# A change to a kernel

A Trainium2 kernel in raw Bass. Each change is traced through the code before it is run; then its result is given, and at the end why.

## The inputs

From the reference program:

~~~python
kernel_name = 'mk_recurrent_d2_jaxref_r4_4bec4d'
~~~

The reference program's inputs, by name, type and shape:

~~~text
L0_attn_out: float32 [4, 1024, 256]
L0_attn_W_write: float32 [256, 256]
L0_attn_W_read: float32 [256, 256]
L0_attn_W_alpha: float32 [2, 256]
L0_attn_W_beta: float32 [2, 256]
L0_attn_A_log: float32 [2]
L0_attn_dt_bias: float32 [2]
L0_ffn_Wr1: float32 [256, 64]
L0_ffn_br1: float32 [64]
L0_ffn_Wr2: float32 [64, 8]
L0_ffn_br2: float32 [8]
L0_ffn_Ws1: float32 [256, 1024]
L0_ffn_bs1: float32 [1024]
L0_ffn_Ws2: float32 [1024, 256]
L0_ffn_bs2: float32 [256]
L0_ffn_We1: float32 [8, 256, 1024]
L0_ffn_be1: float32 [8, 1024]
L0_ffn_We2: float32 [8, 1024, 256]
L0_ffn_be2: float32 [8, 256]
L1_attn_in_proj_w: float32 [1024, 256]
L1_attn_conv_w: float32 [512, 1, 4]
L1_attn_conv_b: float32 [512]
L1_attn_x_proj_w: float32 [48, 512]
L1_attn_dt_proj_w: float32 [512, 16]
L1_attn_dt_proj_b: float32 [512]
L1_attn_A_log: float32 [512, 16]
L1_attn_D_skip: float32 [512]
L1_attn_out_proj_w: float32 [256, 512]
L1_ffn_w1_w: float32 [1024, 256]
L1_ffn_w1_s: float32 [1024]
L1_ffn_w2_w: float32 [1024, 256]
L1_ffn_w2_s: float32 [1024]
L1_ffn_h1_w: float32 [1024, 1024]
L1_ffn_h1_s: float32 [1024]
L1_ffn_h2_w: float32 [1024, 1024]
L1_ffn_h2_s: float32 [1024]
L1_ffn_w3_w: float32 [256, 1024]
L1_ffn_w3_s: float32 [256]
~~~

## The kernel

This version passes the check below. Parts that the changes do not touch are left out, as marked.

~~~python
from contextlib import ExitStack
import concourse.bass as bass
from concourse import mybir
F32 = mybir.dt.float32
U32 = mybir.dt.uint32
I32 = mybir.dt.int32
FR = mybir.dt.float32r
ALU = mybir.AluOpType
ACT = mybir.ActivationFunctionType
AX = mybir.AxisListType
P = 128
B, T, D = 4, 1024, 256
NT = B * T // P
NB = B * T // 512
NSEQ = T // P
NCH = 22
NU = 23
class Count:
    def __init__(self, sem, steps, base=0):
        self.sem, self.place, self.n = sem, {s: base + i + 1 for i, s in enumerate(steps)}, len(steps)
        assert len(self.place) == self.n
    def at(self, name, rnd=0):
        return self.sem, rnd * self.n + self.place[name]
def program(nc, x, wwT, wrT, alog0, dtb0, wh1, br1, wr2, br2, w1a, b1a, w2a, b2a,
            inT, convw, convb, xpT, dpT, dpb, alog1, dsk, opT,
            fch, f1s, f2s, g1s, g2s, f3s, out):
    with ExitStack() as ctx:
        sem = lambda n: ctx.enter_context(nc.semaphore(n))
        pb = [ctx.enter_context(nc.psum_tensor(f"pb{i}", [P, 512], F32)) for i in range(8)]
        base = (nc.sbuf_base + 31) // 32 * 32
        at = [base]
        def sbt(name, shape, dt=F32):
            n = 4
            for k in shape[1:]:
                n *= k
            t = nc.alloc_sbuf_tensor_at(name, shape, dt, offset=at[0])
            at[0] = (at[0] + n + 31) // 32 * 32
            assert at[0] <= nc.sbuf_usable_end, (name, at[0])
            return t
        ident = sbt("ident", [P, P])
        flag = sbt("flag", [1, 8], I32)
        low_end = at[0]
        utri = sbt("utri", [P, P])
        ones = sbt("ones", [P, P])
        bnst = sbt("bnst", [P, 8, 6])
        mv = sbt("mv", [P, NT, 2])
        rstd = sbt("rstd", [P, NT])
        eid = sbt("eid", [1, 24], I32)
        zt = sbt("zt", [P, D])
        p1 = sbt("p1", [P, NT])
# ... lines 51 to 56 stand in the diff
        XS = sbt("XS", [P, NT, D])
        x2d = nc.dram_tensor("x2d", [P, NT, D], F32, kind="Internal").ap()
        xrow = nc.dram_tensor("xrow", [P, NT, D], F32, kind="Internal").ap()
        xg = nc.dram_tensor("xg", [NU * 512, D], F32, kind="Internal").ap()
        yg = nc.dram_tensor("yg", [NU * 512, D], F32, kind="Internal").ap()
        sd = nc.dram_tensor("sd", [P, NT, D], F32, kind="Internal").ap()
        xnd = nc.dram_tensor("xnd", [NB, P, 2, 512], F32, kind="Internal").ap()
        bcd = nc.dram_tensor("bcd", [NB, 32, 512], F32, kind="Internal").ap()
        fhd = nc.dram_tensor("fhd", [NCH, P, 1024], F32, kind="Internal").ap()
        fld = nc.dram_tensor("fld", [NCH, P, 1024], F32, kind="Internal").ap()
        s_stage = sem("s_stage")
        def meet(e, k):
            e.drain().then_inc(s_stage, 1)
            e.wait_ge(s_stage, 5 * k)
        wv = sbt("wv", [P, 2, D])
        wr = sbt("wr", [P, 2, D])
        wh = sbt("wh", [P, 2, 68])
        al = sbt("al", [P, 4])
        RKT = sbt("RKT", [P, 2, 2, B, P + 1])
        mask = sbt("mask", [P, 7, P])
        sq = sbt("sq", [P, P])
        rn = sbt("rn", [P, NT, 2])
        sm = {k: sbt("sm_" + k, [P, NT, 2]) for k in ("e", "beta", "nbeta", "g", "ab", "l", "cum", "ec", "bec", "tl", "tail", "ced")}
        S = sbt("S", [P, 2, B, P])
        nm = ["rk", "ez", "rkdT", "wk", "vsc", "E", "ET", "Ea", "M", "MT", "Dm", "DT", "Pm", "iT", "vn", "vnt"]
        TB = [{k: sbt(f"{k}{h}", [P, 4, P]) for k in nm} for h in range(2)]
        OT = [sbt(f"OT{h}", [P, 4, P]) for h in range(2)]
        craw = sbt("craw", [P, 1024])
        chi = sbt("chi", [P, 1024], FR)
        clo = sbt("clo", [P, 1024], FR)
        cnt = sbt("cnt", [P, NCH])
# ... lines 88 to 113 left out
        at[0] = bot
        WB = [[sbt("W1h0", [P, 2, 1024], FR), sbt("W1l0", [P, 2, 1024], FR), sbt("W2h0", [P, 8, D], FR), sbt("W2l0", [P, 8, D], FR)]]
        assert at[0] <= bot + 32768
        first = []
        for m in range(2):
            at[0] = bot + 16384 * m + 8192
            first.append(sbt(f"first{m}", [P, 2048]))
        fview = [first[m][:].rearrange("p (k e) -> p k e", k=(2, 8)[m]) for m in range(2)]
        at[0] = a_end
# ... lines 123 to 141 left out
        class Chunks:
            def __init__(self, sem, first, steps):
# ... lines 144 to 147 left out
                assert len(self.place) == len(seq)
            def at(self, name, n):
                return self.sem, self.place[name, n]
        order = ["kq", "P1", "t1", "D1", "v", "P2", "t2", "D2", "wkT", "P3", "t3", "D3", "wkS", "P4", "t4", "D4",
                 "P5", "t5", "D5", "P6", "t6", "T6", "vn", "rkT'", "z'", "o", "kk'", "S", "MT'"]
        g_pe = [Chunks(sem(f"g_pe{h}"), ["rkT", "z", "kk", "MT"], order) for h in range(2)]
# ... lines 154 to 163 left out
        for h in range(2):
            us = [(k, 0) for k in ("rkT", "z", "kk", "MT")]
            for m in range(NSEQ):
                us += [(k.rstrip("'"), m + k.endswith("'")) for k in order[:-1] + ["y", "MT'"] if m + k.endswith("'") < NSEQ]
            if h == 0:
                us.insert(us.index(("D4", CNT)) + 1, ("cnt", CNT))
            uses.append(us)
            turn.append({k: i for i, k in enumerate(us)})
# ... lines 172 to 189 left out
        def bc(ap, n, h):
            return ap[:, n:NT:8, h:h + 1].to_broadcast([P, 4, P])
# ... lines 192 to 202 left out
        bcn = lambda ap, f=8: ap[:].rearrange("p (n a) -> p n a", a=1).to_broadcast([P, NT, f])
# ... lines 204 to 208 left out
        def sp_a(e):
# ... lines 210 to 231 left out
            for n in range(NSEQ):
# ... lines 233 to 246 left out
                for q in range(3 * n, min(3 * n + 3, NCH)):
                    e.wait_ge(s_chi, q + 1)
                    e.dma_start(fhd[q], chi[:].bitcast(F32)).then_inc(s_cst, 16)
# ... lines 250 to 254 left out
                    for u in range(3 * q, min(3 * q + 3, NU)):
                        e.dma_start(xg[u * 512:(u + 1) * 512, :].rearrange("(a p) d -> p a d", p=P),
                                    zt[:].rearrange("p (a m) -> p a m", a=1).to_broadcast([P, 4, D])).then_inc(s_xgz, 16)
# ... lines 258 to 352 left out
        def dve_a(e):
# ... lines 354 to 394 left out
            e.tensor_tensor(gt[:], lgt[:, :, 0:8], r2b[:].rearrange("p (a f) -> p a f", a=1).to_broadcast([P, NT, 8]), ALU.add).then_inc(R, 1)
# ... lines 396 to 412 left out
            m0 = mask[:, 0:1, :].to_broadcast([P, 4, P])
            idb = ident[:].rearrange("p (a m) -> p a m", a=1).to_broadcast([P, 4, P])
# ... lines 415 to 442 left out
            def route(q):
                R = r_dve.sem
                iob = io[:].rearrange("p (a f) -> p a f", a=1).to_broadcast([P, NT, 8])
# ... lines 446 to 460 left out
                elif q == 6:
# ... lines 462 to 465 left out
                    e.tensor_tensor(m1[:], idf[:, :, 0:1].to_broadcast([P, NT, 8]), iob, ALU.is_equal).then_inc(R, 1)
                    e.tensor_tensor(m2[:], idf[:, :, 1:2].to_broadcast([P, NT, 8]), iob, ALU.is_equal).then_inc(R, 1)
# ... lines 468 to 491 left out
                elif q == 10:
# ... lines 493 to 501 left out
                    e.scalar_tensor_tensor(out=pos[:], in0=uc[:].rearrange("p (a f) -> p a f", a=1).to_broadcast([P, NT, 8]),
# ... lines 503 to 524 left out
            for n in range(NSEQ):
# ... lines 526 to 532 left out
                for l in range(1, 7):
                    for h in range(2):
                        W = TB[h]
                        e.wait_ge(*g_pe[h].at(f"P{l}", n))
                        e.tensor_tensor(W["Pm"][:], four(gbank(f"P{l}", n, h)), mask[:, l:l + 1, :].to_broadcast([P, 4, P]), ALU.mult).then_inc(g_dve[h].sem, 1)
# ... lines 538 to 713 left out
        def pe_a(e):
# ... lines 715 to 730 left out
            def z(n):
                for h in range(2):
                    bk = gbank("z", n, h)
                    e.wait_ge(*gfree("z", n, h))
                    for b in range(4):
                        t = e.matmul(bk[:, b * P:(b + 1) * P], sm["g"][:, n + 8 * b, h:h + 1].to_broadcast([P, P]), utri[:], start=True, stop=True)
# ... lines 737 to 867 left out
        at[0] = bot + 32768
        WB.append([sbt("W1h1", [P, 2, 1024], FR), sbt("W1l1", [P, 2, 1024], FR), sbt("W2h1", [P, 8, D], FR), sbt("W2l1", [P, 8, D], FR)])
# ... lines 870 to 874 left out
        HH = [(sbt(f"HH{i}", [P, 512], FR), sbt(f"HL{i}", [P, 512], FR)) for i in range(4)]
        XTH = [sbt(f"XTH{i}", [P, 2, 512], FR) for i in range(2)]
        XTL = [sbt(f"XTL{i}", [P, 2, 512], FR) for i in range(2)]
        TM.append(sbt("TM1", [P, 4, D]))
        BU.append(sbt("BU1", [P, 8]))
        B2U.append(sbt("B2U1", [P, 1, D]))
# ... lines 881 to 885 left out
        for i in range(2):
            if i:
                close_at = at[0]
                ACC[1] = sbt("ACC1", [P, 4, D])
            xr.append((sbt(f"xr{i}", [P, 4, D]), sbt(f"sr{i}", [P, 4, D])))
            xo.append(sbt(f"xo{i}", [P, 4, D]))
            xt.append(sbt(f"xt{i}", [P, 2, 512]))
        close_end = at[0]
# ... lines 894 to 897 left out
        s_split, s_trn, s_xth, s_xtl, s_yoc = (sem(n) for n in ("s_split", "s_trn", "s_xth", "s_xtl", "s_yoc"))
# ... lines 899 to 920 left out
        wkeys = list(wuse)
# ... lines 922 to 942 left out
        def sp_units(e):
# ... lines 944 to 947 left out
            for u in range(1, NUN + 3):
# ... lines 949 to 951 left out
                        v = bass.ds(e.snap(rsx, min_val=1, max_val=8), 1)
                    else:
                        v = slice(0, 1)
                    if u >= 2:
                        e.wait_ge(s_split, 4 * (u - 1))
                    e.dma_start(rview[0], w1a[v].rearrange("a (k p) e -> p (a k) e", p=P)).then_inc(s_w1, 16)
                    e.dma_start(rview[1], w2a[v].rearrange("a (k p) e -> p (a k) e", p=P)).then_inc(s_w2, 16)
                if u + 1 < NUN:
                    e.wait_ge(s_trn, 2 * u)
                    unit_rows(u + 1)
                if u <= NU:
                    if u >= 2:
                        e.wait_ge(s_hf, 8 * (u - 1))
                    e.dma_start(BU[u % 2][:], b1a[:, v, :].rearrange("p a i -> p (a i)")).then_inc(s_bu[u % 2], 16)
                    if u >= 2:
                        e.wait_ge(s_yoc, 2 * (u - 1))
                    e.dma_start(B2U[u % 2][:], b2a[:, v, :]).then_inc(s_b2u[u % 2], 16)
                if 2 <= u < NU + 2:
                    e.wait_ge(s_yoc, 2 * (u - 1))
                    e.dma_start(yg[(u - 2) * 512:(u - 1) * 512, :].rearrange("(a p) d -> p a d", p=P), YO[u % 2][:]).then_inc(s_yo[u % 2], 16)
                k = u - NU
                if 0 <= k < NB:
                    if k >= 2:
                        e.wait_ge(f_x2, k - 1)
                    e.dma_start(xr[k % 2][0][:], xv[:, 4 * k:4 * k + 4, :]).then_inc(s_xr[k % 2], 16)
                    e.dma_start(xr[k % 2][1][:], sd[:, 4 * k:4 * k + 4, :]).then_inc(s_xr[k % 2], 16)
                if u == NU + 2:
                    sp_front(e, "weights")
                k = u - NU - 2
                if 0 <= k < NB - 1:
# ... lines 982 to 994 stand in the diff
        def pool_units(e):
            e.wait_ge(s_yo[0], 16 * len(range(0, NU, 2)))
            e.wait_ge(s_yo[1], 16 * len(range(1, NU, 2)))
            for n in range(NT):
                i, m = n % NG, n - NG
                if m >= 0:
                    e.wait_ge(f_add, 8 * (m // 4) + 4 + m % 4 + 1)
                e.indirect_dma_start(GA[i][0][:], None, yg[:, :], off(sl1, n)).then_inc(s_ga[n // 4 % 3], 16)
                e.indirect_dma_start(GA[i][1][:], None, yg[:, :], off(sl2, n)).then_inc(s_ga[n // 4 % 3], 16)
                if n == 15:
                    pool_front(e)
            pool_c(e, [("sp", 0, 0), ("sp", 0, 1)])
        def silu(e, k):
            e.wait_ge(s_yoc, 2 * (NU + k) + 2)
            e.activation(ACC[k % 3][:], ACC[k % 3][:], ACT.Silu).then_inc(f_silu, 1)
        def root(e, k):
            e.wait_ge(f_var, k + 1)
            e.activation(rstd[:, 4 * k:4 * k + 4], rstd[:, 4 * k:4 * k + 4], ACT.Sqrt).then_inc(f_std, 1)
        def closed(e, k, c):
            e.wait_ge(f_tp, 2 * k + c + 1)
            if k >= 2:
                e.wait_ge(s_xnd[k % 2], 16 * (k // 2))
            e.activation(xt[k % 2][:, c, :], xbank(k, c)[:], ACT.Copy).then_inc(f_xt, 1)
        def act_units(e):
            def rows_high(u, c):
                e.wait_ge(s_trn, 2 * u + c + 1)
                if u >= 2:
                    e.wait_ge(s_h, 8 * (u - 1))
                e.activation(XTH[u % 2][:, c, :], wbank("t", u, c)[:], ACT.Copy).then_inc(s_xth, 1)
            for c in range(2):
                rows_high(0, c)
            for q in range(len(steps)):
                u, it = steps[q]
                i = u % 2 if u < NU else NU % 2
                e.wait_ge(s_h, q + 1)
                if q >= 2:
                    e.wait_ge(s_hl, q - 1)
                if it == 0:
                    e.wait_ge(s_bu[i], 16 * (min(u, NU) // 2 + 1))
                e.activation(HF[q % 2][:], wbank("h", q)[:], ACT.Silu, bias=BU[i][:, it:it + 1]).then_inc(s_hf, 1)
                if q >= 4:
                    e.wait_ge(s_ob, q - 3)
                e.wait_ge(s_hf, q + 1)
                e.activation(HH[q % 4][0][:], HF[q % 2][:], ACT.Copy).then_inc(s_hh, 1)
                for kind, k, c in turned_halves(q):
                    rows_high(k, c) if kind == "t" else closed(e, k, c)
                k = u - NU - 1
                if 0 <= k < NB - 1 and it == 2:
                    silu(e, k)
# ... lines 1044 to 1052 stand in the diff
            e.wait_ge(s_xr[k % 2], 32 * (k // 2 + 1))
            e.tensor_tensor(A[:], A[:], xr[k % 2][1][:], ALU.mult).then_inc(f_mul, 1)
            e.wait_ge(f_mul, k + 1)
            e.tensor_tensor(A[:], A[:], xr[k % 2][0][:], ALU.add).then_inc(f_x2, 1)
        def moments2(e, k):
            A = ACC[k % 3]
            e.wait_ge(f_x2, k + 1)
            for j in range(4):
                e.bn_stats(bnst[:, (4 * k + j) % 8, :], A[:, j, :]).then_inc(f_bn, 1)
            e.wait_ge(f_bn, 8 * k + 4)
            for j in range(4):
                e.bn_aggr(mv[:, 4 * k + j, :], bnst[:, (4 * k + j) % 8, :]).then_inc(f_bn, 1)
            e.wait_ge(f_bn, 8 * k + 8)
            e.tensor_scalar(rstd[:, 4 * k:4 * k + 4], mv[:, 4 * k:4 * k + 4, 1], 1e-5, None, ALU.add).then_inc(f_var, 1)
        def normal(e, k):
            e.wait_ge(f_std, k + 1)
            e.reciprocal(rstd[:, 4 * k:4 * k + 4], rstd[:, 4 * k:4 * k + 4]).then_inc(f_rec, 1)
            e.wait_ge(f_rec, k + 1)
            if k >= 2:
                e.wait_ge(f_tp, 2 * k - 2)
            for j in range(4):
                n = 4 * k + j
                e.tensor_scalar(xo[k % 2][:, j, :], ACC[k % 3][:, j, :], mv[:, n, 0:1], rstd[:, n:n + 1], ALU.subtract, ALU.mult).then_inc(f_nrm, 1)
        def dve_units(e):
            def out(u):
                e.wait_ge(s_ob, 8 * (u + 1))
                if u < NU:
                    e.wait_ge(s_b2u[u % 2], 16 * (u // 2 + 1))
                    if u >= 2:
                        e.wait_ge(s_yo[u % 2], 16 * (u // 2))
                else:
                    e.wait_ge(f_add, 8 * (u - NU) + 8)
                for b2 in range(2):
                    sl = slice(2 * b2, 2 * b2 + 2)
                    to = YO[u % 2][:, sl, :] if u < NU else ACC[(u - NU) % 3][:, sl, :]
                    more = B2U[u % 2][:].to_broadcast([P, 2, D]) if u < NU else to
                    e.tensor_tensor(to, obank(u)[b2][:].rearrange("p (a m) -> p a m", a=2), more, ALU.add).then_inc(s_yoc, 1)
# ... lines 1090 to 1159 left out
        def pe_units(e):
            def rows_turned(u, c):
# ... lines 1162 to 1166 left out
                t.then_inc(s_trn, 1)
            for c in range(2):
                rows_turned(0, c)
            for q in range(len(steps) + LAG):
# ... lines 1171 to 1178 left out
                    bk = wbank("h", q)
                    await_bank(e, "h", q)
                    c_ = slice(it * P, (it + 1) * P)
                    n = 0
                    for wt_, xt_ in ((W1h, xh_), (W1h, xl_), (W1l, xh_)):
                        for k in range(2):
                            t = e.matmul(bk[:], wt_[:, k, c_], xt_[k], start=(n == 0), stop=(n == 5))
                            n += 1
                    t.then_inc(s_h, 1)
                for kind, k, c in turned_halves(q):
                    rows_turned(k, c) if kind == "t" else closed_turned(e, k, c)
                pe_c(e, front_pe.get(divmod(q, 8), ()))
                if q >= LAG:
                    q0 = q - LAG
                    u, it = steps[q0]
                    ob = obank(u)
                    W2h, W2l = WB[wslot(u)][2:4]
                    hh, hl = HH[q0 % 4]
                    if it == 0:
                        if u >= 2:
                            e.wait_ge(s_yoc, 2 * (u - 1))
                        if 1 <= u <= NU:
                            e.wait_ge(s_split, 4 * u)
                    e.wait_ge(s_hl, q0 + 1)
                    for b2 in range(2):
                        for j in range(2):
                            c_ = slice((2 * b2 + j) * P, (2 * b2 + j + 1) * P)
                            for m, (ht, wt_) in enumerate(((hh, W2h), (hl, W2h), (hh, W2l))):
                                t = e.matmul(ob[b2][:, j * D:(j + 1) * D], ht[:, c_], wt_[:, it, :],
                                             start=(it == 0 and j == 0 and m == 0), stop=(it == 7 and m == 2), skip_group_check=True)
                    t.then_inc(s_ob, 1)
            for c in range(2):
# ... lines 1211 to 1218 stand in the diff
        cw = sbt("cw", [P, 4, 4])
        cb = sbt("cb", [P, 4])
        xp = sbt("xp", [P, 4, 48])
        dp = sbt("dp", [64, 512])
        al1 = sbt("al1", [P, 4, 16])
        dk = sbt("dk", [P, 4])
        xc = [sbt(f"xc{i}", [P, 515]) for i in range(2)]
        hist = sbt("hist", [P, 4, 3])
        zer = sbt("zer", [P, 3])
        xs = [sbt("xs0", [P, 4, 512])]
        xd = sbt("xd", [64, 512])
        XB = sbt("XB", [P, 2, 512])
        fs = [sbt(f"fs{i}", [P, 8]) for i in range(4)]
        f3b = sbt("f3b", [P, D])
        fsh = sbt("fsh", [P, 8])
        fs2 = sbt("fs2", [P, 8])
        hs = sbt("hs", [P, 64])
        assert at[0] <= bot + 32768
        at[0] = bot + 32768
        xs.append(sbt("xs1", [P, 4, 512]))
        zg = sbt("zg", [P, 4, 512])
        UU = [sbt(f"UU{i}", [P, 2, 512]) for i in range(4)]
        assert at[0] <= free_rows
# ... lines 1242 to 1260 stand in the diff
        s_al, s_neg, s_fsh, s_zer, s_lo, s_lr = (sem(n) for n in ("s_al", "s_neg", "s_fsh", "s_zer", "s_lo", "s_lr"))
        su = [(p, s) for p in range(2) for s in range(16)]
        q_in, q_xp, q_dt, q_z, q_op = (Count(sem("q_" + n), list(range(k))) for n, k in (("in", 4), ("xp", 1), ("dt", 4), ("z", 4), ("op", 2)))
        q_y = Count(sem("q_y"), su)
        c_si, c_xd, c_tz = (Count(sem("c_" + n), list(range(k))) for n, k in (("si", 4), ("xd", 1), ("tz", 4)))
        c_in = Count(sem("c_in"), [f"{n}{i}" for i in range(4) for n in ("pre", "x", "hist")])
        c_sp = Count(sem("c_sp"), [f"{n}{i}" for i in range(4) for n in ("ab", "ex", "ln")])
        c_sp0 = Count(c_sp.sem, [*[f"{n}{i}" for n in ("ab", "ex", "ln") for i in (0, 1)], *[f"{n}{i}" for i in (2, 3) for n in ("ab", "ex", "ln")]])
        c_a = Count(sem("c_a"), [(p, s, c) for p, s in su for c in range(2)])
        c_hs = Count(sem("c_hs"), [(p, s, c) for p, s in su for c in range(2)])
        v_cv = Count(sem("v_cv"), [(i, k) for i in range(4) for k in range(4)])
        v_sp, v_z, v_y, v_op = (Count(sem("v_" + n), list(range(k))) for n, k in (("sp", 4), ("z", 4), ("y", 4), ("op", 2)))
        p_dx = Count(sem("p_dx"), list(range(4)))
        v_sc = Count(sem("v_sc"), [(p, s, c) for p, s in su for c in range(2)])
        v_mu = Count(sem("v_mu"), [(p, s, c) for p, s in su for c in range(2)])
        p_u = Count(sem("p_u"), su)
        p_yg, p_add = Count(sem("p_yg"), [0, 1]), Count(sem("p_add"), [0])
        f_pe = Count(sem("f_pe"), [*[f"f{it}.{m}" for it in range(8) for m in range(2)], *[f"h{m}.{it}" for m in range(2) for it in range(8)], "o0", "o1"])
        f_act = Count(sem("f_act"), ["xh", "th0", *[n for it in range(7) for n in (f"th{it + 1}", f"hh{it}")], "hh7",
                                     *[f"{n}{m}.{it}" for m in range(2) for j in range(4) for n in ("ge", "hh") for it in (2 * j, 2 * j + 1)], "si0", "si1"])
        f_dve = Count(sem("f_dve"), ["xl", *[f"{n}{it}" for it in range(8) for n in ("st", "su")], "sc0", "sc1"])
        f_pool = Count(sem("f_pool"), [*[f"hl{it}" for it in range(8)], *[f"hl{m}.{it}" for m in range(2) for it in range(8)]])
        AFTER = {}
        for half, s, kind, q, ahead in (
                (0, 0, "yd", 1, -1), (0, 3, "op", 0, -1), (0, 4, "od", 0, -1),
                (0, 1, "dt", 2, 0), (0, 2, "da", 2, 0), (0, 3, "sp", 2, 0), (0, 4, "dt", 3, 0), (0, 5, "da", 3, 0), (0, 6, "sp", 3, 0),
                *[(0, 7 + 2 * c + d, k, c, 0) for c in range(4) for d, k in enumerate(("z", "zz"))],
                (1, 0, "yd", 0, 0), *[(1, c + 2 * d, k, c, 1) for c in range(4) for d, k in enumerate(("in", "cv"))],
                (1, 6, "si", 0, 1), (1, 7, "xp", 0, 1),
                *[(1, 8 + 2 * c + d, k, c, 1) for c in range(2) for d, k in ((0, "dt"), (1, "da"), (2, "sp"))]):
            AFTER.setdefault((half, s), []).insert(99 if kind in ("op", "dt", "z", "in", "xp") else 0, (kind, q, ahead))
        COST = {"yd": 1.5, "od": 1.4, "da": 0.0, "sp": 0.7, "zz": 0.8, "cv": 2.8}
        def scan_pieces():
            for blk in range(NB):
                for k, (p, s) in enumerate(su):
                    yield ("u", blk, k), HS
                    for kind, q, ahead in AFTER.get((p, s), ()):
                        if 0 <= blk + ahead < NB:
                            yield (kind, blk + ahead, q), COST.get(kind, 0.0)
                    if s == 15:
# ... lines 1301 to 1310 stand in the diff
                    if i:
                        yield ("fh", blk, i - 1), 0.0
                    for kind in CLOSE[i] if blk == 0 else ():
                        yield (kind, 0, 0), 0.0
                yield ("fh", blk, 7), 1.0
                for i in range(16):
                    yield ("h", blk, i), HH_
                    if i % 2:
                        yield ("hl", blk, i - 1), 0.0
                for i in range(2):
                    yield ("o", blk, i), HO
                yield ("fin", blk, 0), 0.0
        BANKS = {"f": 2, "h": 1, "o": 2, "in": 1, "xp": 1, "dt": 1, "z": 1, "op": 2, "cx": 2}
        def merged():
            total = [sum(c for _, c in g()) for g in (scan_pieces, gate_pieces)]
            todo = [list(scan_pieces()), list(gate_pieces())]
            speed, at_, nxt = (1.0, (total[0] - FSHIFT) / total[1]), [0.0, 0.0], [0, 0]
            emptied, done = [], set()
            def empties(kind, blk, i):
                after = {"f": ("fd", blk, i), "h": ("h", blk, i | 1), "o": ("fin", blk, 0), "in": ("in", blk, i), "xp": ("xp", blk, i),
                         "dt": ("sp", blk, i), "z": ("zz", blk, i), "op": ("od", blk, i), "cx": ("cc", 0, 0)}
                return [after[kind]] * (0 if kind == "o" and i else BANKS[kind])
            while nxt[0] < len(todo[0]) or nxt[1] < len(todo[1]):
                for m in sorted((0, 1), key=lambda v: at_[v] if nxt[v] < len(todo[v]) else 1e9):
                    piece, cost = todo[m][nxt[m]]
                    mine = empties(*piece) if piece[0] in BANKS else []
                    have = emptied + mine
                    if all(have[k - 3] in done or have[k - 3] == piece for k in range(max(3, len(emptied)), len(have))):
                        break
                else:
                    raise AssertionError([todo[v][nxt[v]] for v in (0, 1) if nxt[v] < len(todo[v])] + emptied[-4:])
                emptied += mine
                done.add(piece)
# ... lines 1344 to 1350 stand in the diff
                for m in range(2):
                    wuse2["f", blk, i, m] = len(wuse2)
                tuse["f", blk, i] = len(tuse)
            if kind == "h":
                wuse2["h", blk, i] = len(wuse2)
                tuse["h", blk, i] = len(tuse)
            if (kind == "o" and i == 0) or kind in ("op", "cx"):
                for b2 in range(2):
                    wuse2[kind, blk, b2] = len(wuse2)
            if kind in ("in", "xp", "dt", "z"):
                wuse2[kind, blk, i] = len(wuse2)
        wkeys2, tkeys = list(wuse2), list(tuse)
        def wk(*key):
            return pb[5 + wuse2[key] % 3] if key in wuse2 else wbank(*key)
        def wkfree(*key):
            if key in wuse:
                return bank_free(*key)
            if wuse2[key] < 3:
                return s_wf, 80
            was, blk, i, *m = wkeys2[wuse2[key] - 3]
            if was == "f":
                return f_dve.at(f"st{i}" if m[0] == 0 else f"su{i}", blk)
            if was == "h":
                return f_act.at(f"ge{i // 8}.{i % 8}", blk)
            if was == "in":
                return c_in.at(f"hist{i}", blk)
            if was == "xp":
                return c_xd.at(0, blk)
            if was == "dt":
                return v_sp.at(i, blk)
            if was == "z":
# ... lines 1382 to 1384 left out
            return v_op.at(i, blk) if was == "op" else f_dve.at(f"sc{i}", blk)
        def ttile(*key):
            return tg[tuse[key] % 3]
        def tfree(*key):
            if tuse[key] < 3:
                return s_wf, 80
            was, blk, i = tkeys[tuse[key] - 3]
            return f_pool.at(f"hl{i}" if was == "f" else f"hl{i // 8}.{i % 8}", blk)
        def ha(blk, k):
            return HA[(3 * blk + k) % 2]
        def hafree(blk, k):
            if k == 2:
                return f_pe.at("h0.7", blk)
            return f_pe.at(("h1.7", "o1")[k], blk - 1)
        def chunk_done(n):
            blk, k = n // NCH, n % NCH
            return f_pe.at(f"f{2 * k + 1}.1" if k < 4 else f"h{(k - 4) // 8}.{(k - 4) % 8}" if k < 20 else f"o{k - 20}", blk)
        def abank(n, c):
            return pb[(2 * n + c) % 3]
        def afree(n, c):
            k = 2 * n + c - 3
            return v_mu.at((*su[k // 2 % 32], k % 2), k // 64)
        def ubuf(n):
            return UU[n % 4]
        rpe = nc.tensor.alloc_register("general")
        rsp = nc.sync.alloc_register("general")
        def sp_front(e, step):
            if step == "weights":
                e.wait_ge(s_ob, 8 * NU)
                e.wait_ge(s_split, 4 * NU)
                for o_, i_ in ((iw[:], inT.rearrange("(k p) e -> p k e", p=P)), (cw[:], convw), (cb[:], convb),
                               (xp[:], xpT.rearrange("(k p) e -> p k e", p=P)), (dp[32:48, :], dpT), (dp[48:49, :], dpb), (al1[:], alog1),
                               (dk[:], dsk)):
                    e.dma_start(o_, i_).then_inc(s_wc, 16)
                for o_, i_ in zip(fs, (f1s, f2s, g1s, g2s)):
                    e.dma_start(o_[:], i_).then_inc(s_wf, 16)
                e.dma_start(f3b[:], f3s.partition_broadcast(P)).then_inc(s_wf, 16)
            elif step == "rows":
                e.wait_ge(s_xnd[0], 16)
                e.dma_start(XB[:], xnd[0]).then_inc(s_xb, 16)
            else:
                e.wait_ge(s_yo[0], 16 * len(range(0, NU, 2)))
                e.wait_ge(s_yo[1], 16 * len(range(1, NU, 2)))
# ... lines 1428 to 1440 stand in the diff
                with e.If_ne(rsp, 0):
                    if n:
                        e.wait_ge(s_lr, n)
                    e.dma_start(WL[:].bitcast(F32), fld[n % NCH]).then_inc(s_lo, 16)
            def high(n):
# ... lines 1446 to 1460 stand in the diff
                    e.wait_ge(*c_xd.at(0, blk))
                    e.dma_start(bcd[blk], xd[0:32, :]).then_inc(s_bcd, 16)
                elif kind == "u":
                    n = blk * 32 + i
                    if i == 28:
                        e.wait_ge(s_bcd, 16 * min(blk + 2, NB))
# ... lines 1467 to 1473 stand in the diff
                        e.wait_ge(*f_dve.at("xl", blk))
                        e.dma_start(XB[:], xnd[blk + 1]).then_inc(s_xb, 16)
                elif kind == "cr":
                    e.wait_ge(f_x2, NB)
                    e.dma_start(x2d[:, 4 * NB - 4:4 * NB, :], ACC[(NB - 1) % 3][:]).then_inc(s_x2, 16)
                elif kind == "cc":
                    e.wait_ge(f_xt, 2 * NB)
                    e.dma_start(xnd[NB - 1], xt[1][:]).then_inc(s_xnd[1], 16)
                    e.wait_ge(s_x2, 16 * NB)
                    e.wait_ge(s_xnd[1], 64)
                elif kind == "y" and i == 1:
                    if blk:
                        e.wait_ge(s_out, 16 * blk)
                    e.dma_start(X2a[:], x2d[:, blk * 4:blk * 4 + 4, :]).then_inc(s_x2l, 16)
                elif kind == "f":
                    n = blk * NCH + i // 2
                    if i % 2 == 0:
                        low(n)
                    else:
                        high(n)
                elif kind in ("h", "o"):
                    n = blk * NCH + (4 if kind == "h" else 20) + i
                    low(n)
                    high(n)
                elif kind == "od":
                    e.wait_ge(*p_add.at(0, blk))
                    e.dma_start(out.rearrange("b (n p) d -> p (b n) d", p=P)[:, blk * 4:blk * 4 + 4, :], X2a[:]).then_inc(s_out, 16)
            e.wait_ge(s_out, 16 * NB)
        def pool_front(e):
            e.wait_ge(s_ob, 8 * NU)
# ... lines 1504 to 1506 left out
        def pool_c(e, pieces):
            for kind, blk, i in pieces:
                if kind == "u":
                    for n in range(blk * 32 + i + 2 if blk or i else 0, min(blk * 32 + i + 3, NB * 32)):
                        p, s = su[n % 32]
# ... lines 1512 to 1514 left out
                        if n >= 4:
                            e.wait_ge(*q_y.at(su[(n - 4) % 32], (n - 4) // 32))
                        e.tensor_tensor(ubuf(n)[:], dx[:, 2 * p:2 * p + 2, :],
                                        BB[n % 4][:].rearrange("p (a m) -> p a m", a=1).to_broadcast([P, 2, 512]), ALU.mult).then_inc(p_u.sem, 1)
# ... lines 1519 to 1528 left out
                elif kind == "od":
                    e.wait_ge(*v_op.at(1, blk))
                    e.wait_ge(s_x2l, 16 * (blk + 1))
                    e.tensor_tensor(X2a[:], X2a[:], GG[:], ALU.add).then_inc(p_add.sem, 1)
# ... lines 1533 to 1551 left out
        def dve_c(e, pieces):
            for kind, blk, i in pieces:
# ... lines 1554 to 1575 left out
                elif kind == "u":
                    p, s = su[i]
# ... lines 1578 to 1580 left out
                    for c in range(2):
# ... lines 1582 to 1589 left out
                        if c == 0:
                            e.wait_ge(s_cl[n % 3], 16 * (n // 3 + 1))
                        e.wait_ge(*v_sc.at((p, s, c), blk))
                        e.tensor_tensor(uu[:, c, :], abank(n, c)[:], CC[n % 3][:], ALU.mult).then_inc(v_mu.sem, 1)
# ... lines 1594 to 1605 left out
                elif kind == "od":
                    for b2 in range(2):
                        e.wait_ge(*q_op.at(b2, blk))
                        e.wait_ge(*f_act.at(f"si{b2}", blk))
                        e.tensor_tensor(GG[:, 2 * b2:2 * b2 + 2, :], wk("op", blk, b2)[:].rearrange("p (a m) -> p a m", a=2),
                                        GG[:, 2 * b2:2 * b2 + 2, :], ALU.mult).then_inc(v_op.sem, 1)
                elif kind == "split":
# ... lines 1613 to 1624 left out
                elif kind == "fin":
# ... lines 1626 to 1628 left out
                    sc = f3b[:].rearrange("p (a m) -> p a m", a=1).to_broadcast([P, 2, D])
                    for b2 in range(2):
                        e.tensor_tensor(GG[:, 2 * b2:2 * b2 + 2, :], wk("o", blk, b2)[:].rearrange("p (a m) -> p a m", a=2), sc, ALU.mult).then_inc(f_dve.sem, 1)
        def act_steps(e):
            for i in range(2):
                e.wait_ge(*q_dt.at(i, 0))
                if i == 0:
                    e.wait_ge(s_split, 4 * NU)
                e.activation(dt[:, i, :], wk("dt", 0, i)[:], ACT.Abs).then_inc(c_sp.sem, 1)
            e.wait_ge(s_wc, 16 * 8)
            e.activation(al1[:], al1[:], ACT.Exp).then_inc(s_al, 1)
            for i in range(2):
                e.wait_ge(*c_sp0.at(f"ab{i}"))
                e.activation(dt[:, i, :], dt[:, i, :], ACT.Exp, scale=-1.0).then_inc(c_sp.sem, 1)
            for i in range(2):
                e.wait_ge(*c_sp0.at(f"ex{i}"))
                e.activation(dt[:, i, :], dt[:, i, :], ACT.Ln, bias=1.0).then_inc(c_sp.sem, 1)
        def act_c(e, pieces):
            for kind, blk, i in pieces:
# ... lines 1648 to 1692 left out
                elif kind == "u":
                    if blk == 0 and i == 0:
                        e.wait_ge(s_neg, 1)
                    for n in range(blk * 32 + i + 1 if blk or i else 0, min(blk * 32 + i + 2, NB * 32)):
                        p, s = su[n % 32]
                        if s == 0:
                            e.wait_ge(*v_sp.at(2 * p + 1, n // 32))
                        for c in range(2):
                            k = 2 * n + c - 3
                            if k >= 0:
                                e.wait_ge(*afree(n, c))
                                if k // 64 % 2 == 0:
                                    e.activation(hs[:, k % 64:k % 64 + 1], abank(n, c)[:, 511:512], ACT.Copy).then_inc(c_hs.sem, 1)
                                    e.wait_ge(*c_hs.at((*su[k // 2 % 32], k % 2), k // 128))
                            e.activation(abank(n, c)[:], dt[:, 2 * p + c, :], ACT.Exp, scale=al1[:, 2 * p + c, s:s + 1]).then_inc(c_a.sem, 1)
                elif kind == "split":
# ... lines 1709 to 1719 left out
                elif kind == "fh":
# ... lines 1721 to 1724 left out
                    e.wait_ge(*f_dve.at(f"su{i}", blk))
# ... lines 1726 to 1744 left out
                elif kind == "fin":
                    for b2 in range(2):
                        g2 = GG[:, 2 * b2:2 * b2 + 2, :]
                        e.wait_ge(*f_dve.at(f"sc{b2}", blk))
                        e.activation(g2, g2, ACT.Silu).then_inc(f_act.sem, 1)
        def pe_c(e, pieces):
# ... lines 1751 to 1757 left out
            def add_up(n):
                blk, (p, s) = n // 32, su[n % 32]
                for c in range(2):
                    e.wait_ge(*v_mu.at((p, s, c), blk))
# ... lines 1762 to 1765 left out
            for kind, blk, i in pieces:
# ... lines 1767 to 1814 left out
                elif kind == "f":
                    n = blk * NCH + i // 2
                    if i % 2 == 0:
                        e.wait_ge(s_wh[n % 4], 16 * (n // 4 + 1))
                    for m in range(2):
# ... lines 1820 to 1824 left out
                        for q, (c_, xh_, xl_) in enumerate(pairs):
                            e.matmul(bk[:], WH[n % 4][:, c_], xh_, start=(q == 0), stop=False)
# ... lines 1827 to 1829 left out
                        for q, (c_, xh_, xl_) in enumerate(pairs):
                            t = e.matmul(bk[:], WH[n % 4][:, c_], xl_, start=False, stop=(q == 1))
                        t.then_inc(f_pe.sem, 1)
                elif kind == "h":
# ... lines 1834 to 1837 left out
                    e.wait_ge(s_wh[n % 4], 16 * (n // 4 + 1))
                    e.wait_ge(*wkfree("h", blk, i))
                    pairs = [(slice(k * P, (k + 1) * P), hh[:, k, :], hl[:, k, :]) for k in range(8)]
                    for k, (c_, xh_, xl_) in enumerate(pairs):
                        if it == 0:
                            e.wait_ge(*f_act.at(f"hh{k}" if m == 0 else f"hh0.{k}", blk))
                        e.matmul(bk[:], WH[n % 4][:, c_], xh_, start=(k == 0), stop=False)
                    low(n, bk, pairs, True)
                    for k, (c_, xh_, xl_) in enumerate(pairs):
                        if it == 0:
                            e.wait_ge(*f_pool.at(f"hl{k}" if m == 0 else f"hl0.{k}", blk))
                        t = e.matmul(bk[:], WH[n % 4][:, c_], xl_, start=False, stop=(k == 7))
                    t.then_inc(f_pe.sem, 1)
                elif kind == "o":
# ... lines 1852 to 1854 left out
                    e.wait_ge(s_wh[n % 4], 16 * (n // 4 + 1))
# ... lines 1856 to 1859 left out
                    for part, ht, wt in ((0, hh, WH[n % 4]), (1, hh, WL), (2, hl, WH[n % 4])):
# ... lines 1861 to 1884 left out
        def _(e):
# ... lines 1886 to 1890 left out
            pe_c(e, order)
        @block.vector
        def _(e):
# ... lines 1894 to 1897 left out
            dve_c(e, order)
        @block.scalar
        def _(e):
# ... lines 1901 to 1904 left out
            act_c(e, order)
        @block.gpsimd
        def _(e):
# ... lines 1908 to 1911 left out
            pool_c(e, order)
def ffn_chunks(I, c):
# ... lines 1914 to 1918 left out
    for q in range(4):
        out.append([w[k, 2 * q + j] for j in range(2) for w in (w1, w2) for k in range(2)])
    for w in (h1, h2):
        for it in range(8):
            out.append([w[k, it] for k in range(8)])
    for q in range(2):
        out.append([w3[4 * q + k, e] for k in range(4) for e in range(2)])
# ... lines 1926 to 1967 left out
~~~

## The check

Each version is built for the chip and then run in the instruction-level simulator with its race detector on. The run must end, and the outputs must be finite and agree with the reference within bounds. A version can fail by a data race, a semaphore race, a deadlock, NaN or inf, wrong values, a read of memory that it has not written, or a refusal by the build. The simulator fills memory that was never written with NaN and refuses most reads of bytes that still belong to an earlier tile. The race detector takes semaphore waits and drains, with what follows from them, as order. Queue order serves between TensorE's matmuls and transposes, except in the row-tile case below; on another engine it does not order a compute instruction's write after an earlier compute instruction's read, whatever the distance. It also counts as data races, when nothing orders them, two engines on one PSUM bank and 32-partition quadrant, reads included; two matmuls from different row tiles of one tiling mode into one bank and quadrant; and two Pool instructions in which different Q7 cores both read or both write the same 16 partitions, the cores being counted from each operand's start partition. A wait on an engine's compute instruction covers its earlier compute instructions. Most reads of SBUF or PSUM bytes last written under another tensor's name are refused, padding included.

## Change 1, to the kernel above

~~~diff
--- before.py
+++ after.py
@@ -51,6 +51,7 @@
         p2 = sbt("p2", [P, NT])
         sl1 = sbt("sl1", [P, NT], U32)
         sl2 = sbt("sl2", [P, NT], U32)
+        tm0_at = at[0]
         TM, BU, B2U = [sbt("TM0", [P, 4, D])], [sbt("BU0", [P, 8])], [sbt("B2U0", [P, 1, D])]
         bot = at[0]
         XNT = sbt("XNT", [P, 2, NT * P])
@@ -982,13 +983,13 @@
                     e.wait_ge(f_x2, k + 1)
                     e.dma_start(x2d[:, 4 * k:4 * k + 4, :], ACC[k % 3][:]).then_inc(s_x2, 16)
                 k = u - NU - 3
+                if k == NB - 2:
+                    sp_front(e, "spread")
                 if 0 <= k < NB - 1:
                     e.wait_ge(f_xt, 2 * k + 2)
                     e.dma_start(xnd[k], xt[k % 2][:]).then_inc(s_xnd[k % 2], 16)
                     if k == 0:
                         sp_front(e, "rows")
-                    if k == NB - 2:
-                        sp_front(e, "spread")
             e.wait_ge(s_x2, 16 * (NB - 1))
             e.wait_ge(s_xnd[0], 64)
             e.wait_ge(s_xnd[1], 48)
@@ -1044,9 +1045,9 @@
                 if 0 <= k < NB - 1 and it == 5:
                     root(e, k)
                 act_c(e, front_act.get((u, it), ()))
+            act_steps(e)
             for c in range(2):
                 closed(e, NB - 2, c)
-            act_steps(e)
         def residual(e, k):
             A = ACC[k % 3]
             e.wait_ge(f_silu, k + 1)
@@ -1211,8 +1212,9 @@
                 closed_turned(e, NB - 2, c)
         HS, HF_, HH_, HO, FSHIFT = 4.0, 4.2, 6.6, 7.6, 4.0
         at[0] = low_end
-        X2a = sbt("X2a", [P, 4, D])
-        GG = sbt("GG", [P, 4, D])
+        tg = [sbt("tg0", [P, 512])]
+        at[0] = tm0_at
+        WH = [sbt("WH0", [P, 1024], FR)]
         assert at[0] <= bot
         at[0] = bot
         iw = sbt("iw", [P, 2, 1024])
@@ -1242,19 +1244,21 @@
         at[0] = free_rows
         dt = sbt("dt", [P, 4, 512])
         dx = sbt("dx", [P, 4, 512])
-        BB = [sbt(f"BB{i}", [P, 512]) for i in range(4)]
+        BB = [sbt(f"BB{i}", [P, 512]) for i in range(3)]
+        CC = [sbt("CC0", [P, 512])]
         assert at[0] <= free_end
-        CC = [sbt(f"CC{i}", [P, 512]) for i in range(3)]
+        BB.append(sbt("BB3", [P, 512]))
+        CC += [sbt(f"CC{i}", [P, 512]) for i in (1, 2)]
+        X2a = sbt("X2a", [P, 4, D])
+        GG = sbt("GG", [P, 4, D])
         XBh = sbt("XBh", [P, 2, 512], FR)
         XBl = sbt("XBl", [P, 2, 512], FR)
         ow = sbt("ow", [P, 4, D])
         HA = [(sbt(f"HAh{i}", [P, 8, 512], FR), sbt(f"HAl{i}", [P, 8, 512], FR)) for i in range(1)]
-        WH = [sbt(f"WH{i}", [P, 1024], FR) for i in range(4)]
+        WH += [sbt(f"WH{i}", [P, 1024], FR) for i in (1, 2, 3)]
         WL = sbt("WL", [P, 1024], FR)
-        tg = [sbt(f"tg{i}", [P, 512]) for i in range(3)]
-        assert at[0] <= close_at
-        at[0] = close_end - 32768
-        assert at[0] <= close_at
+        tg += [sbt(f"tg{i}", [P, 512]) for i in (1, 2)]
+        assert at[0] <= close_at and at[0] + 32768 >= close_end
         HA.append((sbt("HAh1", [P, 8, 512], FR), sbt("HAl1", [P, 8, 512], FR)))
         s_wc, s_wf, s_bcd, s_x2l, s_out, s_xb = (sem(n) for n in ("s_wc", "s_wf", "s_bcd", "s_x2l", "s_out", "s_xb"))
         s_bl, s_cl, s_wh = [sem(f"s_bl{i}") for i in range(4)], [sem(f"s_cl{i}") for i in range(3)], [sem(f"s_wh{i}") for i in range(4)]
@@ -1301,10 +1305,12 @@
                         yield ("y", blk, p), 0.0
             for kind, q in (("yd", 1), ("op", 0), ("od", 0)):
                 yield (kind, NB - 1, q), 1.6
+        FIRST = [("split", 0, 0)]
         CLOSE = [(), ("cs",), ("cr",), ("cq",), ("cn",), ("cx", "cc"), (), ()]
         def gate_pieces():
             for blk in range(NB):
-                yield ("split", blk, 0), 1.0
+                if blk:
+                    yield ("split", blk, 0), 1.0
                 for i in range(8):
                     yield ("f", blk, i), HF_
                     yield ("fd", blk, i), 0.0
@@ -1344,7 +1350,7 @@
                 nxt[m] += 1
                 at_[m] += cost * speed[m]
                 yield piece
-        order = list(merged())
+        order = FIRST + list(merged())
         wuse2, tuse = {}, {}
         for kind, blk, i in order:
             if kind == "f":
@@ -1428,13 +1434,21 @@
                 e.wait_ge(*c_xd.at(0, 0))
                 e.dma_start(bcd[0], xd[0:32, :]).then_inc(s_bcd, 16)
                 e.wait_ge(s_bcd, 16)
-                for n in range(4):
+                for n in range(3):
                     spread_b(e, n)
+                spread_c(e, 0)
+                e.wait_ge(s_trn, 2 * (NU + NB))
+                e.dma_start(WH[0][:].bitcast(F32), fhd[0]).then_inc(s_wh[0], 16)
         def spread_b(e, n):
             blk, (p, s) = n // 32, su[n % 32]
             if n >= 4:
                 e.wait_ge(*p_u.at(su[(n - 4) % 32], (n - 4) // 32))
             e.dma_start(BB[n % 4][:], bcd[blk, s:s + 1, :].to_broadcast([P, 512])).then_inc(s_bl[n % 4], 16)
+        def spread_c(e, n):
+            blk, (p, s) = n // 32, su[n % 32]
+            if n >= 3:
+                e.wait_ge(*v_mu.at((*su[(n - 3) % 32], 1), (n - 3) // 32))
+            e.dma_start(CC[n % 3][:], bcd[blk, 16 + s:17 + s, :].to_broadcast([P, 512])).then_inc(s_cl[n % 3], 16)
         def sp_c(e):
             e.reg_load(rsp, flag[0:1, 0:1])
             def low(n):
@@ -1446,15 +1460,10 @@
                 if n + 4 < NB * NCH:
                     e.wait_ge(*chunk_done(n))
                     e.dma_start(WH[n % 4][:].bitcast(F32), fhd[(n + 4) % NCH]).then_inc(s_wh[n % 4], 16)
-            def spread_c(n):
-                blk, (p, s) = n // 32, su[n % 32]
-                if n >= 3:
-                    e.wait_ge(*v_mu.at((*su[(n - 3) % 32], 1), (n - 3) // 32))
-                e.dma_start(CC[n % 3][:], bcd[blk, 16 + s:17 + s, :].to_broadcast([P, 512])).then_inc(s_cl[n % 3], 16)
-            for n in range(4):
+            spread_b(e, 3)
+            spread_c(e, 1)
+            for n in (1, 2, 3):
                 e.dma_start(WH[n][:].bitcast(F32), fhd[n]).then_inc(s_wh[n], 16)
-                if n < 2:
-                    spread_c(n)
             e.dma_start(ow[:], opT.rearrange("(k p) e -> p k e", p=P)).then_inc(s_wc, 16)
             for kind, blk, i in order:
                 if kind == "xp":
@@ -1467,7 +1476,7 @@
                     if n + 4 < NB * 32:
                         spread_b(e, n + 4)
                     if n + 2 < NB * 32:
-                        spread_c(n + 2)
+                        spread_c(e, n + 2)
                     if i == 14 and blk + 1 < NB:
                         e.wait_ge(*q_z.at(3, blk))
                         e.wait_ge(*f_act.at("xh", blk))
~~~

### Trace

1. Hunks in order.
- `tm0_at` records the address where TM0 starts.
- sp_units: `sp_front(e, "spread")` moves ahead of the `xnd[6]` store (NB = 8, so k = 6).
- act_units: `act_steps(e)` moves ahead of the two `closed(e, NB - 2, c)`.
- Layout: X2a and GG leave `low_end`. tg0 goes to `low_end`, and WH0 goes to `tm0_at`.
- Upper layout: BB3, CC0, X2a, GG, XBh, XBl, ow, HA0, WH1..3, WL, tg1 and tg2 shift, and HA1 now follows tg2 directly.
- gate_pieces: `("split", 0, 0)` becomes FIRST, before everything in `order`.
- "spread": BB0..2, CC0 and WH0 load early. sp_c then issues BB3, CC1 and WH1..3. `spread_c` takes `e`.

2. WH0 over TM0. TM0 is 4*256*4 = 4096 bytes, and WH0 is 1024*4 = 4096 bytes at the same address. `assert at[0] <= bot` holds, since BU0 (32) and B2U0 (1024) still lie below `bot`. Can the load overtake a transpose that reads TM0? The load waits for `s_trn` at 2*(23+8) = 62. rows_turned increments once per (u, c), and silu's `s_yoc` wait of 2*(NU+k)+2 shows one unit per closing block, so there are 31 units and 62 is the final count. The last TM0 reader is covered by that line.

3. Early BB and CC loads. BB0..2 and CC0 occupy the four 2048-byte places that BB0..3 held before, so the range up to `free_end` is unchanged. CC0 is read behind `s_cl[0]` at 16, and its source `bcd[0]` sits behind `s_bcd` at 16. BB3 is issued in sp_c on `s_bl[3]`, once. WH0 gets one increment on `s_wh[0]`, and WH1..3 one each. The counts agree with the waits `16 * (n // 4 + 1)`.

4. Reordered SP and ACT. SP at u = 32 now waits for `c_xd` before the xnd[6] store. ACT runs act_steps before closed(6). act_steps waits for q_dt, s_split at 92 and s_wc at 128. The weights were issued at u = 25 on SP, so s_wc does not depend on the moved block. Does q_dt need a bank that closed(6) frees? The lines that place dt in front_pe are left out, so this stays undecided. No printed line closes a cycle.

5. Space. X2a and GG add 8192 bytes above, while WH0 and tg0 remove 4096 + 2048, so the run up to tg2 grows by 2048. The start of HA1 must lie at or above `close_end - 32768` and at or below `close_at`. The distance from close_at to close_end is ACC1 4096 + xr1 and sr1 8192 + xo1 4096 + xt1 4096 = 20480, so a window of 12288 bytes exists. The absolute total cannot be formed from the printed lines.

6. tg0 over the low region. Offsets from `low_end`: utri 0..512, ones 512..1024, bnst (8*6*4 = 192) 1024..1216, mv (32*2*4 = 256) 1216..1472, rstd (128) 1472..1600, eid (96) 1600..1696, zt from 1696. tg0 is 512*4 = 2048 bytes, 0..2048. It therefore covers all of bnst, mv and rstd. Are those dead when tg0 is first used?

7. Last users of bnst, mv and rstd. In act_units both silu and root stop at `k < NB - 1`, so block 7 is closed inside `order`: `CLOSE = [(), ("cs",), ("cr",), ("cq",), ("cn",), ("cx", "cc"), (), ()]`. SP's "cr" waits for `f_x2` at NB, so the residual of block 7 belongs to this stretch. The bodies for the other engines are left out, but the helpers are printed. moments2(7) writes bnst slots 28%8..31%8 = 4..7 (bytes 1120..1216), mv[28..31] (1440..1472) and rstd[28..31] (1584..1600). root(7) rewrites rstd, and normal(7) reads mv and rstd.

8. Users of tg0. `ttile` gives tg[tuse % 3]: f0 takes tg0, f1 tg1, f2 tg2, f3 tg0. `tfree` returns `f_pool.at("hl0")` for f3, so Pool's hl0 is the last user of the f0 tile. The piece order for block 0 is f0 fd0, f1 fd1 fh0 cs, f2 fd2 fh1 cr, f3 fd3 fh2 cq, f4 fd4 fh3 cn. The tile is thus alive from f0 through fh0, and again from f3 through fh3. Closing block 7 falls among these pieces.

9. Does anything order DVE's bnst/mv/rstd writes of block 7 against hl0? moments2 waits for f_x2 and f_bn, and residual waits for f_silu, s_xr and f_mul. None of these comes from f_pool. ACT's silu follows its own work and is not shown to wait for Pool. The bn_stats writes therefore overlap bytes of tg0 that Pool's hl0 may still be reading, with no printed order between the two.

10. Second use. f3's tile needs hl0 and its matmuls. Those matmuls need banks freed by earlier st/su results, which do not cover the later DVE statistics. The tile for f3 is filled at f3, before cq and cn. If moments come first, f3's tile overwrites mv and rstd before root and normal read them. If moments come after, they overwrite columns of a live tile. Either way two different tiles are live in the same bytes. Before the change low_end held X2a, first loaded at `kind == "y" and i == 1`, at the end of block 0's scan and behind the close.

11. FIRST. The split of block 0 moves ahead of all merged pieces. It has no BANKS entry and no tuse entry, so it takes no bank and no tile itself. XBh and XBl are written from XB, loaded at "rows" behind `s_xnd[0]`. Nothing printed breaks here.

12. Ranking. The overlap of tg0 with bnst, mv and rstd is present on every schedule. The accesses met first are tile accesses of tg0 (hl0, or the fill for f3) against DVE's statistics writes, unordered across engines, which is a data race. A read of rstd or mv after tg0 replaced them, a stale-tile read, comes later at root or normal. The dt bank question and the upper space total remain smaller, unresolved risks. The forecast is a data race.

Verdict before the run: it fails with a data race (chance of passing: 12 in 100).

### Result

The version read memory that it had not written, or went out of bounds.

~~~text
RuntimeError: Attempt to read data for sbuf tensor bnst_53 (id: 10) accessed memory that's potentially conflicting with
  - tg0_219 (line 36, 
~~~

## Trying a fix

Steps 6, 7 and 9 found it: bnst_53, at bytes 1024..1216 from low_end, is read while tg0_219 holds bytes 0..2048; the message is cut after "line 36,". The repair must keep bnst, mv and rstd outside tg0, through block 7.

~~~diff
--- before.py
+++ after.py
@@ -43,9 +43,9 @@
         utri = sbt("utri", [P, P])
         ones = sbt("ones", [P, P])
+        eid = sbt("eid", [1, 24], I32)
+        zt = sbt("zt", [P, D])
         bnst = sbt("bnst", [P, 8, 6])
         mv = sbt("mv", [P, NT, 2])
         rstd = sbt("rstd", [P, NT])
-        eid = sbt("eid", [1, 24], I32)
-        zt = sbt("zt", [P, D])
         p1 = sbt("p1", [P, NT])
         p2 = sbt("p2", [P, NT])
~~~

After the reorder utri, ones, eid and zt fill bytes 0..2144, so tg0 at 0..2048 ends below bnst at 2144, and mv and rstd follow at 2336 and 2592. The sum up to p1 stays 2720, so no later address moves. The risk is a late use of eid or zt in a left-out line, or a fault elsewhere in the change, such as WH0 over TM0, that the stopped run hid. Neither has printed evidence, so a pass is likelier. Chance of passing: 82 in 100.

The patched version passed the check.

The run confirms that the statistics survive once they lie at 2144..2720, above tg0 at 0..2048; the patched version was not run on a chip. The words "Steps 6, 7 and 9 found it" above say too much: those steps found the overlap, and none of them named the read of `bnst` that was refused. The patch cures the fault, adds no wait and gives up no part of the change. tg0 still covers `utri`, `ones`, `eid` and most of `zt`. Declaring the three tiles ahead of `low_end = at[0]` would separate the same bytes; that place was not tried.

## Why change 1 failed

The deciding rule is the check's: most reads of SBUF or PSUM bytes last written under another tensor's name are refused. Before the change X2a lay at `low_end`, but its first load stands at `kind == "y" and i == 1`, likely after the close. The addresses are the same on a chip, so a tile write that lands between `bn_stats` and `bn_aggr` would destroy the statistics there too; this was not run.

The trace in hindsight. Steps 6 to 8 reached the real overlap. Step 12 went wrong. It said the accesses "met first are tile accesses of tg0", a data race, and placed the stale read "later at root or normal". `moments2` itself has a reader: `e.bn_aggr(mv[:, 4 * k + j, :], bnst[:, (4 * k + j) % 8, :])` follows `bn_stats` and comes before root and normal. The message names no instruction; among the printed lines this is the only read of `bnst`, and the lines that place it among the pieces are left out. Step 7 listed only the `bnst` writes and left this read out. Setting it beside the tile lifetimes would have shown a refused read as the earlier candidate.

Step 9 argued from missing waits although the piece bodies are left out, so "no printed order" did not make a race certain.

By step 6's own offsets tg0 also covers `utri`, `ones`, `eid` and 352 bytes of `zt`, whose last uses the trace did not check. In the patched version it covers 928 bytes of `zt`, and the check passed.

The risks that steps 4 and 12 left open, the dt bank question and the upper space total, did not fail in the patched version, which keeps the moved `act_steps` and the upper layout.

To carry over. When a buffer moves over small statistics tiles whose last block is deferred into the new phase, list every write and every read-back of those tiles, including reads inside the same helper. Two names live in the same bytes can fail at the first such read as a stale-tile refusal, before any race is reported.
